# A change to a kernel

A Trainium2 kernel in raw Bass. Each change is traced through the code before it is run; then its result is given, and at the end why.

## The kernel

This version passes the check below. Parts that the changes do not touch are left out, as marked.

~~~python
import concourse.bass as bass
from concourse import mybir
from contextlib import ExitStack
def build_gnn(nc, x, src_cols, dst_cols, src_rows, dst_rows, edge_t, w1n, w1r, w2n, w2r, b1, b2,
              wab, wc, lb, gamma_beta, out, edges):
    F32, BF16, I32, I16 = mybir.dt.float32, mybir.dt.bfloat16, mybir.dt.int32, mybir.dt.int16
    ALU = mybir.AluOpType
    ACT = mybir.ActivationFunctionType
    AX = mybir.AxisListType
    ds = bass.ds
    P = 128
    NP, F = x.shape
    NT = NP // P
    NB = 7
    NI = NT // NB
    GT = 4
    GE = GT * P
    NG = edge_t.shape[0]
    TILES = NG * GT
    E = edges
    SL = 4
    ITER = NG // SL
    H2 = 2 * F
# ... lines 24 to 29 stand in the diff
    assert NI * NB == NT and ITER * SL == NG and NG % 4 == 0 and NT == ITER
    HALF = NG // 2
    ctx = ExitStack()
    with ctx:
        def sb(name, shape, dt=F32):
            return ctx.enter_context(nc.sbuf_tensor(name, shape, dt))
        def dram(name, shape, dt=F32):
            return nc.dram_tensor(name, shape, dt).ap()
        def sem(name):
            return ctx.enter_context(nc.semaphore(name))
        h_tab = [dram("h0_tab", (NP, F)), dram("h1_tab", (NP, F))]
        p_tab = dram("p_tab", (NP, H2))
        z_tab = dram("z_tab", (NG, P, 2 * GE))
        m_tab = dram("m_tab", (NG * GE, MW))
        win_tab = dram("win_tab", (NG,), I32)
        base_tab = dram("base_tab", (TILES * NT,))
        dst16_tab = dram("dst16_tab", (NG, GE), I16)
        X = sb("X", [P, NT, F])
        H = sb("H", [P, NT, F])
        Q = sb("Q", [P, 3, NT, H2], BF16)
        stats = sb("stats", [P, 2, NG, 6])
# ... lines 51 to 55 left out
        WAB = sb("WAB", [P, 2 * H2])
        WC = sb("WC", [P, H2])
# ... lines 58 to 62 left out
        upper = sb("upper", [P, F])
        upper_bf = sb("upper_bf", [P, F], BF16)
        ident = sb("ident", [P, F])
# ... lines 66 to 68 left out
        words = sb("words", [1, NG], I32)
        words2 = sb("words2", [1, NG], I32)
        inv_deg = sb("inv_deg", [P, NT])
        ones = sb("ones", [P, P])
# ... lines 73 to 76 left out
        q_space = Q[:].rearrange("p a b c -> p (a b c)").bitcast(F32)
        def carve(space, at, *shape, dt=F32):
            n = 1
            for d in shape:
                n *= d
            w = n if dt in (F32, I32) else n // 2
            assert at + w <= space.shape[1], (at, w)
            v = space[:, at:at + w]
            if dt != F32:
                v = v.bitcast(dt)
            if len(shape) == 2:
                v = v.rearrange("p (a b) -> p a b", a=shape[0])
            elif len(shape) == 3:
                v = v.rearrange("p (a b c) -> p a b c", a=shape[0], b=shape[1])
            return v, at + w
        AGG, _ = carve(arena, 0, NT, F + 1)
        qr, a = carve(arena, SL * GT * H2, 2, 3 * H2)
        p_s, a = carve(arena, NT * (F + 1), 2, NB * H2)
        ht, a = carve(arena, a, 2, NB * F)
        prow, a = carve(arena, 0, SL * GT, H2)
        ebuf, a = carve(arena, a, SL, GE)
        d16, a = carve(arena, a, SL, GE, dt=I16)
        oht, a = carve(arena, a, 2, GE, dt=BF16)
        zb, a = carve(arena, a, SL, 2 * GE)
        dr_i, a = carve(q_space, 0, 2, GE, dt=I32)
        dr16, a = carve(q_space, a, 2, GE, dt=I16)
        dst_i, a = carve(q_space, a, TILES, dt=I32)
        gmn_i, a = carve(q_space, a, 2, dt=I32)
        gmx_i, a = carve(q_space, a, 2, dt=I32)
# ... lines 106 to 113 stand in the diff
        ranked, a = carve(q_space, a, WT * NT)
        rank, a = carve(q_space, a, WT)
        hist, a = carve(q_space, a, TILES)
        brow, a = carve(q_space, a, WT * NT)
        hist_t, a = carve(q_space, a, TILES // KB * NT)
        base_s, a = carve(q_space, a, TILES // KB * NT)
# ... lines 120 to 127 stand in the diff
        msg_t, a = carve(q_space, a, 2, GE)
        mrow, a = carve(q_space, a, SL, GT, MW)
        mrow_in, a = carve(q_space, a, SL, GT, MW)
        shot, a = carve(q_space, a, 2, GE)
        MSUM, _ = carve(arena, 0, NT, F)
        outs, _ = carve(q_space, 0, 3, NB * F)
        PS = ctx.enter_context(nc.psum_tensor("PS", [P, 8, 512], F32))
        def pair_sums(bank, cols):
            return PS[:, ds(bank, 1), cols].rearrange("p a f -> p (a f)")
        def banks(n):
            return PS[:, n:n + 2, :].rearrange("p a b -> p (a b)")[:, 0:NB * F]
# ... lines 139 to 144 left out
        def ring(name, n):
            return [sem(f"{name}{k}") for k in range(n)]
# ... lines 147 to 152 left out
        in_idx, in_x, in_w = sem("in_idx"), ring("in_x", NI), sem("in_w")
        iota_done, consts = sem("iota_done"), sem("consts")
        natural_ready = sem("natural_ready")
        natural_stored, words_in = sem("natural_stored"), sem("words_in")
        wait_done = sem("wait_done")
        floats_ready = sem("floats_ready")
        chain = sem("dve_chain")
        srt_step = sem("sort_step")
        ln = Sems()
# ... lines 162 to 168 stand in the diff
            k.onehot_ready, k.sum_ready = sem(f"conv{c}_onehot_ready"), sem(f"conv{c}_sum_ready")
            k.sum_added = sem(f"conv{c}_sum_added")
            k.group_done = sem(f"conv{c}_group_done")
            conv.append(k)
            n = Sems()
            n.product = sem(f"node{c}_product")
            if c == 0:
# ... lines 176 to 179 left out
            n.root_staged, n.root_turned = sem(f"root{c}_staged"), sem(f"root{c}_turned")
            n.root_lhs, n.root_product, n.root_done = (
# ... lines 182 to 185 left out
        pq.p_ready, pq.p_stored = sem("pq_p_ready"), ring("pq_p_stored", 2)
        pq.part, pq.rest = ring("pq_part", 3), ring("pq_rest", 2)
        srt = Sems()
        srt.win_ready, srt.winhot_ready = sem("sort_win_ready"), sem("sort_winhot_ready")
        srt.hist_ready, srt.hist_taken = sem("sort_hist_ready"), sem("sort_hist_taken")
        srt.total_ready, srt.hist_turned = sem("sort_total_ready"), sem("sort_hist_turned")
        srt.hist_t_ready, srt.base_summed, srt.base_ready = (
            sem("sort_hist_t_ready"), sem("sort_base_summed"), sem("sort_base_ready"))
        srt.base_stored, srt.base_in = sem("sort_base_stored"), sem("sort_base_in")
        srt.passed_ready, srt.words_summed = sem("sort_passed_ready"), sem("sort_words_summed")
        srt.words_ready = sem("sort_words_ready")
        srt.ranked, srt.pos_ready = sem("sort_ranked"), sem("sort_pos_ready")
        p1 = Sems()
        p1.oht_ready, p1.oht_used, p1.z_ready = sem("pass1_oht_ready"), sem("pass1_oht_used"), sem("pass1_z_ready")
        p1.done, p1.stats_done = sem("pass1_done"), sem("pass1_stats_done")
        p1.edges_landed, p1.z_stored = ring("pass1_edges_landed", SL), ring("pass1_z_stored", SL)
        norm = Sems()
        norm.step, norm.var, norm.root = sem("norm_step"), sem("norm_var"), sem("norm_root")
        norm.ready = sem("norm_ready")
        ms = Sems()
        ms.z_in, ms.act_step, ms.dve_step = ring("msg_z_in", SL), sem("msg_act_step"), sem("msg_dve_step")
        ms.abs_ready, ms.ln_ready, ms.gate_ready = sem("msg_abs_ready"), sem("msg_ln_ready"), sem("msg_gate_ready")
        ms.soft_ready, ms.msg_t_ready, ms.turned = sem("msg_soft_ready"), sem("msg_t_ready"), sem("msg_turned")
        ms.row_ready, ms.scattered, ms.pads_zeroed = (
            sem("msg_row_ready"), ring("msg_scattered", SL), sem("msg_pads_zeroed"))
        sg = Sems()
        sg.row_in, sg.hot_ready, sg.sums_zeroed = ring("sum_row_in", SL), sem("sum_hot_ready"), sem("sum_zeroed")
        sg.sum_ready, sg.sum_added, sg.summed = sem("sum_ready"), sem("sum_added"), sem("sum_summed")
        fin = Sems()
        fin.turned, fin.added, fin.out = sem("fin_turned"), sem("fin_added"), ring("fin_out", 3)
        def stepper(eng, s, base=0):
            n = [0]
            def step(ins):
                n[0] += 1
                ins.then_inc(s, 1)
                eng.wait_ge(s, base + n[0])
            step.n = n
            return step
        def windows(eng, g, words=words):
            word = nc.values_load(words[0:1, ds(g, 1)], engines=(eng.engine,), min_val=0,
                                  max_val=64 * (NT - 1) + NT - 1,
                                  skip_runtime_bounds_check_because="src and dst lie in the padded nodes")
            return eng.snap(word // 64), eng.snap(word % 64 + 1)
        def window(w):
            return nc.s_assert_within(w, 0, NT - 1,
                                      skip_runtime_bounds_check_because="src and dst lie in the padded nodes")
# ... lines 232 to 237 stand in the diff
                for s in range(SL):
                    body(i, s)
            with eng.Fori(lead, ITER) as i:
                for s in range(SL):
                    body(i, s)
            for n in range(lag):
                body(ITER + n // SL, n % SL)
        def back(i, s, n):
            k = -((s - n) // SL)
            i, s = i - k if k else i, s - n + k * SL
            if isinstance(i, int) and not 0 <= i < ITER:
                return None
            return i, s
        def rows_of(tab, i):
            return tab[ds(i * (NB * P), NB * P), :].rearrange("(j p) f -> p j f", p=P)
        def sorted_rows(g):
            return m_tab[ds(g * GE, GE), :].rearrange("(t p) f -> p t f", p=P)
        def columns(tab, g):
            return tab[:, ds(g * GT, GT)]
        def row16(tab, g):
            return tab[ds(g, 1), :].to_broadcast([P, GE])
        def square(tab, g):
            return tab[ds(g, 1)].rearrange("a p e -> (a p) e")
# ... lines 261 to 267 left out
        def pq_bank(c, half):
            b = 2 + 3 * (c % 2)
            return PS[:, b:b + pq_tiles(c)[1], half * H2:(half + 1) * H2]
# ... lines 271 to 273 left out
        def q_rest(c):
            return qr[:, c % 2, 0:pq_tiles(c)[1] * H2].rearrange("p (a b) -> p a b", b=H2)
        def all_stored(eng, ring):
            for q in range(len(ring)):
                eng.wait_ge(ring[q], 16 * len(range(q, NI, len(ring))))
        block = ctx.enter_context(nc.Block())
        @block.sync
        def _(sp):
            for i in range(NI):
                sp.dma_start(X[:, i * NB:(i + 1) * NB, :], rows_of(x, i)).then_inc(in_x[i], 16)
# ... lines 284 to 294 left out
            store_h(ln.source, ln, h_tab[0])
# ... lines 296 to 301 left out
            def load_base(i):
                sp.dma_start(brow[0:1, :], base_tab[ds(i * (WT * NT), WT * NT)].rearrange("(a b) -> a b", a=1)
# ... lines 304 to 309 left out
            with sp.Fori(0, ITER - 1) as i:
                sp.wait_ge(srt.ranked, i + 1)
                load_base(i + 1)
            for i in range(NI):
                sp.wait_ge(pq.p_ready, len(SUBS) * (i + 1))
                sp.dma_start(rows_of(p_tab, i), p_s[:, i % 2, :].rearrange("p (j f) -> p j f", f=H2)
                             ).then_inc(pq.p_stored[i % 2], 16)
            def load_edges(g, s):
                sp.dma_start(ebuf[:, s, :], square(edge_t, g)).then_inc(p1.edges_landed[s], 16)
                sp.dma_start(d16[:, s, :], row16(dst16_tab, g)).then_inc(p1.edges_landed[s], 16)
# ... lines 320 to 323 left out
            def edges_in_z_out(i, s):
                g = i * SL + s
                if not (isinstance(i, int) and i == ITER - 1):
                    sp.wait_ge(p1.done, g + SL + 1)
                    load_edges(g + SL, s)
                sp.wait_ge(p1.z_ready, g + SL + 1)
                sp.dma_start(square(z_tab, g), zb[:, s, :]).then_inc(p1.z_stored[s], 16)
            with sp.Fori(0, ITER - 1) as i:
                for s in range(SL):
                    edges_in_z_out(i, s)
            for s in range(SL):
                edges_in_z_out(ITER - 1, s)
            for s in range(SL):
                sp.wait_ge(p1.z_stored[s], 16 * ITER)
            sp.wait_ge(p1.done, NG + SL)
            with sp.Fori(0, ITER) as i:
# ... lines 340 to 343 left out
            for s in range(SL):
                sp.wait_ge(ms.scattered[s], 16 * GT * ITER)
            for s in range(SL):
                sp.dma_start(mrow_in[:, s], sorted_rows(s)).then_inc(sg.row_in[s], 16)
            with sp.Fori(0, ITER - 1) as i:
# ... lines 349 to 357 left out
        @block.gpsimd
        def _(pool):
            nc.gpsimd.iota(iota_i[:], pattern=[[1, F]], base=0, channel_multiplier=0).then_inc(iota_done, 1)
            nc.gpsimd.iota(win_i[:, 0, :], pattern=[[-P, NT]], base=0, channel_multiplier=0).then_inc(iota_done, 1)
            nc.gpsimd.iota(win_i[:, 1, :], pattern=[[P, NT]], base=0, channel_multiplier=1).then_inc(iota_done, 1)
            nc.gpsimd.iota(group_at_i, pattern=[[GE, NG]], base=0, channel_multiplier=0).then_inc(iota_done, 1)
# ... lines 364 to 389 stand in the diff
            for g in range(NG):
                s = g % SL
                pool.wait_ge(ms.row_ready, g + 3)
                for k in range(GT):
                    t = g * GT + k
                    nc.gpsimd.indirect_dma_start(m_tab, bass.IndirectOffsetOnAxis(pos_i[:, t:t + 1], 0),
                                                 mrow[:, s, k, :], None).then_inc(ms.scattered[s], 16)
                if g == 0:
                    pool.wait_ge(p1.stats_done, NG)
                    for q in range(SL):
                        pool.wait_ge(p1.z_stored[q], 16 * ITER)
                    nc.gpsimd.memset(MSUM.rearrange("p a b -> p (a b)"), 0.0).then_inc(sg.sums_zeroed, 1)
        @block.scalar
        def _(act):
            def squares(k):
# ... lines 405 to 410 left out
                nc.scalar.activation(stat[:, 3, :], stat[:, 2, :], ACT.Sqrt).then_inc(k.root, 1)
            squares(ln)
            for c in range(2):
                k, n = conv[c], node[c]
                if c == 0:
                    act.wait_ge(in_idx, 48)
                    nc.scalar.copy(dr16[0:HALF], dr_i[0:HALF]).then_inc(natural_ready, 1)
                    nc.scalar.copy(src_f[:], src_i[:])
# ... lines 419 to 438 stand in the diff
                        nc.scalar.activation(node_tiles(H, i), o_s[:, i % 2, :], ACT.Relu).then_inc(n.h_ready, 1)
                else:
                    squares(n)
            def turned_h(i):
                act.wait_ge(pq.turned, i + 1)
                if i >= 2:
                    act.wait_ge(pq.product, len(SUBS) * (i - 1))
                nc.scalar.copy(ht[:, i % 2, :], banks(0)).then_inc(pq.evicted, 1)
            def second_part(c):
                act.wait_ge(pq.rest[0], c + 1)
                nc.scalar.copy(q_part(c, 1), q_rest(c)).then_inc(pq.part[1], 1)
            turned_h(0)
            for c in range(CH):
# ... lines 452 to 455 left out
                nc.scalar.copy(p_s[:, i % 2, j0 * H2:j1 * H2].rearrange("p (j f) -> p j f", f=H2), pq_bank(c, 0)
                               ).then_inc(pq.p_ready, 1)
                nc.scalar.copy(q_part(c, 0), pq_bank(c, 1)).then_inc(pq.part[0], 1)
# ... lines 459 to 463 left out
            def evict(i, s):
                g = i * SL + s
                act.wait_ge(p1.done, g + SL + 1)
                if not (isinstance(i, int) and i == 0):
                    act.wait_ge(p1.z_stored[s], i * 16)
                    act.wait_ge(p1.stats_done, g - SL + 1)
                for h in range(2):
                    ins = nc.scalar.activation(zb[:, s, h * GE:(h + 1) * GE], PS[:, 2 * s + h, :], ACT.Identity,
                                               bias=LB[:, h:h + 1])
                ins.then_inc(p1.z_ready, 1)
            all_stored(act, pq.p_stored)
            act.wait_ge(pq.part[2], CH)
            act.sem_inc(p1.z_ready, SL)
# ... lines 477 to 485 left out
            def gate(i, s):
                g = i * SL + s
                act.wait_ge(ms.soft_ready, g + SL + 1)
                nc.scalar.activation(soft[:, s, 0:GE], soft[:, s, 0:GE], ACT.Exp, scale=-1.0
                                     ).then_inc(ms.gate_ready, 1)
            def take_rows(i, s):
                g, q = i * SL + s, s % 2
                act.wait_ge(ms.turned, g + 3)
                if not (isinstance(i, int) and i == 0):
                    act.wait_ge(ms.scattered[s], i * (16 * GT))
                nc.scalar.copy(mrow[:, s, :, 0:F], PS[:, 2 + q, :].rearrange("p (a b) -> p a b", b=F))
                nc.scalar.copy(mrow[:, s, :, F:F + 1].rearrange("p a b -> p (a b)"), columns(src_f, g)
# ... lines 498 to 506 left out
            act.sem_inc(ms.row_ready, 2)
            in_turn(act, 3, pass2)
        @block.vector
        def _(dve):
            v = nc.vector
            step = stepper(dve, chain)
            dve.wait_ge(iota_done, 4)
            step(v.tensor_copy(iota[:], iota_i[:]))
            step(v.tensor_copy(wneg[:], win_i[:, 0, :]))
            step(v.tensor_copy(wpos[:], win_i[:, 1, :]))
            step(v.tensor_scalar(ident[:], iota[:], wpos[:, 0:1], None, ALU.is_equal))
            step(v.tensor_copy(group_at, group_at_i))
            step(v.tensor_scalar(upper[:], iota[:], wpos[:, 0:1], None, ALU.is_gt))
            v.tensor_copy(upper_bf[:], upper[:]).then_inc(consts, 1)
            def inverse_root(step, var, root, inv, tmp):
                step(v.reciprocal(inv, root))
                step(v.tensor_tensor(tmp, inv, inv, ALU.mult))
                step(v.tensor_tensor(tmp, tmp, var, ALU.mult))
                step(v.tensor_scalar(tmp, tmp, -0.5, 1.5, ALU.mult, ALU.add))
                step(v.tensor_tensor(inv, inv, tmp, ALU.mult))
            def row_sum(i):
                return v.tensor_reduce(stat[:, 0, i * NB:(i + 1) * NB], X[:, i * NB:(i + 1) * NB, :], AX.X, ALU.add)
            def layer_norm(k, out_ready):
                step(v.tensor_scalar(stat[:, 1, :], stat[:, 0, :], -1.0 / F, None, ALU.mult))
                for i in range(NI + 1):
                    if i < NI:
                        t = slice(i * NB, (i + 1) * NB)
                        v.tensor_tensor(H[:, t, :], X[:, t, :], bc(stat[:, 1, t], F), ALU.add).then_inc(k.centred, 1)
                    if i >= 1:
                        dve.wait_ge(k.squared, i)
                        v.tensor_reduce(stat[:, 0, (i - 1) * NB:i * NB], as_tiles(o_s[:, (i - 1) % 2, :]), AX.X, ALU.add
                                        ).then_inc(k.squares_used, 1)
                dve.wait_ge(k.squares_used, NI)
                v.tensor_scalar(stat[:, 2, :], stat[:, 0, :], 1.0 / F, EPS, ALU.mult, ALU.add).then_inc(k.var, 1)
                dve.wait_ge(k.root, 1)
                inverse_root(step, stat[:, 2, :], stat[:, 3, :], stat[:, 4, :], stat[:, 5, :])
                for i in range(NI):
                    t = slice(i * NB, (i + 1) * NB)
                    v.scalar_tensor_tensor(H[:, t, :], H[:, t, :], 0.0, bc(stat[:, 4, t], F), ALU.max, ALU.mult
                                           ).then_inc(out_ready, 1)
                    yield i
            for i in range(NI):
                dve.wait_ge(in_x[i], 16)
                step(row_sum(i))
# ... lines 551 to 554 left out
            step(v.tensor_reduce(gmn_i[0:HALF], d, AX.X, ALU.min))
            step(v.tensor_reduce(gmx_i[0:HALF], d, AX.X, ALU.max))
            step(v.tensor_scalar(gmn_i[0:HALF], gmn_i[0:HALF], 7, None, ALU.logical_shift_right))
            step(v.tensor_scalar(gmx_i[0:HALF], gmx_i[0:HALF], 7, None, ALU.logical_shift_right))
            v.scalar_tensor_tensor(gw_i[0:HALF], gmn_i[0:HALF], 64.0, gmx_i[0:HALF], ALU.mult, ALU.add
                                   ).then_inc(natural_ready, 1)
            def add_sums(k, n, w):
                dve.wait_ge(k.sum_ready, n)
# ... lines 563 to 578 stand in the diff
            def place_by_rank(i):
                dve.wait_ge(srt.ranked, i + 1)
                at = dve.snap(i * 3)
                v.tensor_tensor(ranked.rearrange("p (h b) -> p h b", h=2), PS[:, 4:6, 0:WT * NT // 2],
                                winhot.rearrange("p (h a) b -> p h (a b)", h=2), ALU.mult).then_inc(srt_step, 1)
                dve.wait_ge(srt_step, at + 1)
                v.tensor_reduce(rank, ranked.rearrange("p (a b) -> p a b", b=NT), AX.X, ALU.add).then_inc(srt_step, 1)
                dve.wait_ge(srt_step, at + 2)
                v.tensor_copy(pos_i[:, ds(i * WT, WT)], rank).then_inc(srt_step, 1)
                dve.wait_ge(srt_step, at + 3)
                dve.sem_inc(srt.pos_ready, 1)
            def sort_tables():
                dve.wait_ge(srt.hist_taken, ITER + 1)
                step(v.tensor_reduce(total[0:NT, 0:1], hist[0:NT, :], AX.X, ALU.add))
                v.tensor_scalar(total_rep[0:NT, :], ones[0:NT, 0:KB], total[0:NT, 0:1], None, ALU.mult
# ... lines 594 to 600 stand in the diff
                step(v.tensor_scalar(passed[0:NT, 1, :], group_at[0:NT, :], total[0:NT, 3:4], None, ALU.is_ge))
                v.tensor_tensor(passed[0:NT, 0, :], passed[0:NT, 0, :], passed[0:NT, 1, :], ALU.add
                                ).then_inc(srt.passed_ready, 1)
# ... lines 604 to 610 stand in the diff
            step(v.tensor_scalar(pos_i[:], src_i[:], 7, None, ALU.logical_shift_right))
            v.tensor_copy(src_win, pos_i[:]).then_inc(srt.win_ready, 1)
            dve.wait_ge(srt.win_ready, 1)
            for c in range(2):
# ... lines 615 to 638 stand in the diff
                    step(v.reciprocal(inv_deg[:], stat[:, 0, :]))
                def combine(i):
                    t = slice(i * NB, (i + 1) * NB)
                    dve.wait_ge(n.product, i + 1)
                    if c == 0 and i >= 2:
                        dve.wait_ge(n.h_ready, i - 1)
                    o = as_tiles(o_s[:, i % 2, :])
                    step(v.tensor_tensor(o, as_tiles(banks(4 + i % 2 * 2)), bc(inv_deg[:, t], F), ALU.mult))
                    if c == 0:
                        v.tensor_tensor(o, o, H[:, t, :], ALU.add).then_inc(n.source, 1)
                    else:
                        v.tensor_tensor(X[:, t, :], o, X[:, t, :], ALU.add).then_inc(n.x_ready, 1)
                        dve.wait_ge(n.x_ready, i + 1)
                        step(row_sum(i))
# ... lines 653 to 673 left out
            def onehot_by_window(i, s, pair):
                lo, hi = windows(dve, i * SL + s)
                dve.wait_ge(p1.edges_landed[s], i * 32 + 32)
                with dve.Fori(lo, hi) as w:
                    m, w = tick(dve, pair), window(w)
                    dve.wait_ge(p1.oht_used, m)
                    v.tensor_scalar(oht[:, ds(m % 2, 1), :].rearrange("p a e -> p (a e)"), d16[:, s, :],
                                    wpos[:, ds(w, 1)], None, ALU.is_equal).then_inc(p1.oht_ready, 1)
            def count_z(g, s, valid=GE):
                dve.wait_ge(p1.z_ready, g + SL + 1)
                for h in range(2):
                    ins = v.bn_stats(stats[:, h, ds(g, 1), :].rearrange("p a b -> p (a b)"),
                                     zb[:, s, h * GE:h * GE + valid])
                ins.then_inc(p1.stats_done, 1)
            dve.wait_ge(pq.part[2], CH)
            all_stored(dve, pq.p_stored)
            pair = dve.alloc_register("dve_pair2")
            dve.reg_mov(pair, 0)
            def pass1(i, s):
                if back(i, s, 0):
                    onehot_by_window(i, s, pair)
                at = back(i, s, 1)
                if at:
                    g = at[0] * SL + at[1]
                    count_z(g, at[1], E - g * GE if isinstance(g, int) and g == NG - 1 else GE)
                if s == SL - 1 and not (isinstance(i, int) and i == ITER):
# ... lines 700 to 702 left out
            dve.wait_ge(p1.stats_done, NG)
# ... lines 704 to 707 left out
            v.tensor_scalar(bn[:, 4:6], mv[:, 1, :], EPS, None, ALU.add).then_inc(norm.var, 1)
# ... lines 709 to 715 left out
            def take_z(i, s):
# ... lines 717 to 722 left out
                v.tensor_scalar(zin[:, s, GE:2 * GE], zin[:, s, GE:2 * GE], bn[:, 9:10], bn[:, 11:12],
                                ALU.mult, ALU.add).then_inc(ms.dve_step, 1)
# ... lines 725 to 732 left out
            def message(i, s):
# ... lines 734 to 736 left out
                v.tensor_tensor(msg_t[:, q, :], soft[:, s, 0:GE], soft[:, s, GE:2 * GE], ALU.mult
# ... lines 738 to 744 left out
            dve.sem_inc(ms.soft_ready, SL)
            in_turn(dve, 2, pass2)
            pair, before = dve.alloc_register("dve_pair3"), dve.alloc_register("dve_before3")
            dve.reg_mov(pair, 0)
            dve.reg_mov(before, 0)
            def add_sum(n):
                dve.wait_ge(sg.sum_ready, n)
                dve.wait_ge(sg.sum_added, n)
                a = MSUM[:, ds(dve.snap(before, min_val=0, max_val=NT - 1), 1), :].rearrange("p a b -> p (a b)")
                v.tensor_tensor(a, a, pair_sums((n + 1) % 2, slice(0, F)), ALU.add).then_inc(sg.sum_added, 1)
            dve.wait_ge(sg.sums_zeroed, 1)
            dve.sem_inc(sg.sum_added, 1)
            v.memset(PS[:, 0, 0:F], 0.0).then_inc(sg.sum_ready, 1)
            with dve.Fori(0, ITER) as i:
                for s in range(SL):
                    lo, hi = windows(dve, i * SL + s, words2)
                    dve.wait_ge(sg.row_in[s], i * 16 + 16)
                    src = mrow_in[:, s, :, F:F + 1].rearrange("p a b -> p (a b)")
                    with dve.Fori(lo, hi) as w:
                        n, w = tick(dve, pair), window(w)
                        v.scalar_tensor_tensor(shot[:, ds(n % 2, 1), :].rearrange("p a (t b) -> p (a t) b", b=P),
                                               bc(src, P), wneg[:, ds(w, 1)], rep(iota[:], GT),
                                               ALU.add, ALU.is_equal).then_inc(sg.hot_ready, 1)
                        add_sum(n)
                        dve.reg_mov(before, w)
            add_sum(tick(dve, pair))
            for i in range(NI):
# ... lines 772 to 774 left out
                v.tensor_tensor(outs[:, i % 3, :], banks(4 + i % 2 * 2), node_tiles(X, i), ALU.add
                                ).then_inc(fin.added, 1)
        @block.tensor
        def _(pe):
            mm, turn = nc.tensor.matmul, nc.tensor.transpose
# ... lines 780 to 783 left out
            def place(b, j):
                return PS[:, b + j // 4, (j % 4) * F:(j % 4 + 1) * F]
            for c in range(2):
                k, n = conv[c], node[c]
                pair = pe.alloc_register(f"pe_pair{c}")
                pe.reg_mov(pair, 0)
                wn, wr, b = (W1N, W1R, B1) if c == 0 else (W2N, W2R, B2)
                pe.sem_inc(n.root_turned, 1)
                if c == 1:
                    pe.wait_ge(srt.total_ready, 1)
# ... lines 794 to 800 stand in the diff
                       rep(upper[0:NT, 0:NT], blocks), start=True, stop=False, skip_group_check=True)
                    mm(PS[0:KB, 5, 0:blocks * NT], upper[0:KB, 0:KB], hist_t[0:KB, :], start=False, stop=False,
                       skip_group_check=True)
                    for blk in range(blocks - 1):
                        rest = blocks - 1 - blk
                        ins = mm(PS[0:KB, 5, (blk + 1) * NT:blocks * NT].rearrange("p (k w) -> p k w", w=NT),
                                 ones[0:KB, 0:KB], rep(hist_t[0:KB, blk * NT:(blk + 1) * NT], rest),
# ... lines 808 to 831 stand in the diff
                        mm(PS[:, 7, 0:1], ones_bf[:], ones_bf[:, 0:1], start=True, stop=True).then_inc(k.group_done, 1)
                        if s == 1:
                            pe.wait_ge(srt.winhot_ready, i + (1 + c * ITER))
                            if c == 0:
                                for t in range(WT):
                                    ins = mm(PS[0:NT, 5, t:t + 1], winhot[:, t, :], ones_bf[:, 0:1],
                                             start=True, stop=True)
                                ins.then_inc(srt.hist_ready, 1)
                            else:
                                pe.wait_ge(srt.base_in, i * 16 + 16)
                                for h in range(2):
                                    cols = WT * NT // 2
                                    mm(PS[:, 4 + h, 0:cols], upper_bf[:],
                                       winhot.rearrange("p (h a) b -> p h (a b)", h=2)[:, h, :], start=True, stop=False)
                                    ins = mm(PS[:, 4 + h, 0:cols], ones[0:1, :], brow[0:1, h * cols:(h + 1) * cols],
                                             start=False, stop=True)
# ... lines 848 to 864 stand in the diff
                    pe.wait_ge(srt.pos_ready, ITER)
                for i in range(NI):
                    if i >= 2:
                        pe.wait_ge(node[0].source if c == 0 else node[1].x_ready, i - 1)
                    for j in range(NB):
                        ins = mm(place(4 + i % 2 * 2, j), AGG[:, i * NB + j, 0:F], wn[:], start=True, stop=True)
                    ins.then_inc(n.product, 1)
            def turn_h(i):
# ... lines 873 to 875 left out
                for j in range(NB):
                    ins = turn(place(0, j), H[:, i * NB + j, :], ident[:])
                ins.then_inc(pq.turned, 1)
            turn_h(0)
            for c in range(CH):
# ... lines 881 to 886 left out
                for j in range(j0, j1):
                    bank = PS[:, 2 + 3 * (c % 2) + j - j0, :]
                    ins = mm(bank, ht[:, i % 2, j * F:(j + 1) * F], WAB[:], start=True, stop=True)
                ins.then_inc(pq.product, 1)
            pe.wait_ge(pq.part[2], CH)
            pe.sem_inc(p1.done, SL)
            pe.sem_inc(p1.oht_used, 2)
            pair = pe.alloc_register("pe_pair2")
            pe.reg_mov(pair, 0)
            with pe.Fori(0, ITER) as i:
                for s in range(SL):
                    g = i * SL + s
                    lo, hi = windows(pe, g)
                    pe.wait_ge(p1.edges_landed[s], i * 32 + 32)
                    pe.wait_ge(p1.z_ready, g + 1)
                    for h in range(2):
                        mm(PS[:, 2 * s + h, :], WC[:, h * F:(h + 1) * F], ebuf[:, s, :], start=True, stop=False,
                           skip_group_check=True)
                    with pe.Fori(lo, hi) as w:
                        m, w = tick(pe, pair), window(w)
                        pe.wait_ge(p1.oht_ready, m)
                        hot = oht[:, ds(m % 2, 1), :].rearrange("p a e -> p (a e)")
                        for h in range(2):
                            for j in range(3):
                                part = Q[:, j, ds(w, 1), h * F:(h + 1) * F].rearrange("p a b -> p (a b)")
# ... lines 912 to 918 stand in the diff
                                     prow[:, s * GT + t, h * F:(h + 1) * F], ident[:], start=False, stop=t == GT - 1,
                                     skip_group_check=True)
                    ins.then_inc(p1.done, 1)
            def turn_msg(i, s):
                g, q = i * SL + s, s % 2
                pe.wait_ge(ms.msg_t_ready, g + 1)
                pe.wait_ge(ms.row_ready, g + 1)
                for t in range(GT):
                    ins = turn(PS[:, 2 + q, t * P:(t + 1) * P], msg_t[:, q, t * P:(t + 1) * P], ident[:])
                ins.then_inc(ms.turned, 1)
            pe.wait_ge(norm.ready, 1)
            pe.sem_inc(ms.turned, 2)
            in_turn(pe, 0, turn_msg)
            pair = pe.alloc_register("pe_pair3")
            pe.reg_mov(pair, 0)
            with pe.Fori(0, ITER) as i:
                for s in range(SL):
                    lo, hi = windows(pe, i * SL + s, words2)
                    with pe.Fori(lo, hi):
                        m = tick(pe, pair)
                        pe.wait_ge(sg.hot_ready, m)
                        pe.wait_ge(sg.sum_added, m)
                        for t in range(GT):
                            hot = shot[:, ds(m % 2, 1), t * P:(t + 1) * P].rearrange("p a e -> p (a e)")
                            ins = mm(pair_sums(m % 2, slice(0, F)), mrow_in[:, s, t, 0:F], hot,
                                     start=t == 0, stop=t == GT - 1)
                        ins.then_inc(sg.sum_ready, 1)
                    mm(PS[:, 7, 0:1], ones_bf[:], ones_bf[:, 0:1], start=True, stop=True).then_inc(sg.summed, 1)
            pe.wait_ge(sg.sum_added, pe.snap(tick(pe, pair) + 1))
            for i in range(NI):
                if i >= 2:
                    pe.wait_ge(fin.added, i - 1)
                for j in range(NB):
                    ins = turn(place(4 + i % 2 * 2, j), MSUM[:, i * NB + j, :], ident[:])
                ins.then_inc(fin.turned, 1)
def kernel(x, src, dst, edge_attr_128, L0_gnn_W1_nbr, L0_gnn_W1_root, L0_gnn_b1, L0_gnn_W2_nbr,
# ... lines 955 to 959 left out
    P, GE = 128, 512
    N, F = x.shape
    E = src.shape[0]
    NP = -(-N // P) * P
    NG = -(-E // GE)
    EP = NG * GE
# ... lines 966 to 972 left out
    arrays = {
        "x": padded(x, NP, 0),
        "src_cols": c(sp.reshape(EP // P, P).T), "dst_cols": c(dp.reshape(EP // P, P).T),
        "src_rows": sp.reshape(NG, GE), "dst_rows": dp.reshape(NG, GE),
        "edge_t": c(padded(edge_attr_128, EP, 0).reshape(NG, GE, F).transpose(0, 2, 1)),
# ... lines 978 to 991 left out
~~~

## The check

Each version is built for the chip and then run in the instruction-level simulator with its race detector on. The run must end, and the outputs must be finite and agree with the reference within bounds. A version can fail by a data race, a semaphore race, a deadlock, NaN or inf, wrong values, a read of memory that it has not written, or a refusal by the build. The simulator fills memory that was never written with NaN and refuses most reads of bytes that still belong to an earlier tile.

## Change 1, to the kernel above

~~~diff
--- before.py
+++ after.py
@@ -24,6 +24,8 @@
     MW = F + 4
     WT = 16
     KB = 112
+    CR = 8
+    CS = 4
     EPS = 1e-5
     SUBS = [(0, 3), (3, 5), (5, 7)]
     CH = len(SUBS) * NI
@@ -106,8 +108,8 @@
         gw_i, a = carve(q_space, a, 2, dt=I32)
         group_at_i, a = carve(q_space, a, NG, dt=I32)
         group_at, a = carve(q_space, a, NG)
-        rows, a = carve(q_space, a, SL * GT, F)
-        onehot, a = carve(q_space, a, 2, GE)
+        rows, a = carve(q_space, a, CR * GT, F)
+        onehot, a = carve(q_space, a, CS, GE)
         hs, a = carve(q_space, a, F)
         hst, a = carve(q_space, a, F)
         winhot, a = carve(q_space, a, WT, NT, dt=BF16)
@@ -120,8 +122,8 @@
         total, a = carve(q_space, a, 4)
         total_rep, a = carve(q_space, a, KB)
         passed, a = carve(q_space, a, 2, NG)
-        stat, a = carve(q_space, a, 6, NT)
         o_s, a = carve(q_space, a, 2, NB * F)
+        stat, a = carve(q_space, max(a, 3 * NT * F - 6 * NT), 6, NT)
         src_win = stats[:].rearrange("p a b c -> p (a b c)")[:, 0:TILES]
         zin, a = carve(q_space, 0, SL, 2 * GE)
         soft, a = carve(q_space, a, SL, 2 * GE)
@@ -162,7 +164,7 @@
         table_sems(ln, "ln")
         norm_sems(ln, "ln")
         agg_zeroed = sem("agg_zeroed")
-        rows_landed = ring("rows_landed", SL)
+        rows_landed, p_landed = ring("rows_landed", CR), ring("p_landed", SL)
         conv, node = [], []
         for c in range(2):
             k = Sems()
@@ -232,6 +234,11 @@
         def tick(eng, reg):
             eng.reg_add(reg, reg, 1)
             return eng.snap(reg, min_val=1, max_val=NG * NT)
+        def in_pairs(eng, body):
+            with eng.Fori(0, ITER // 2) as d:
+                for p in range(2):
+                    body(d * 2 + p, p, d)
+            body(ITER - 1, 0, ITER // 2)
         def in_turn(eng, lag, body):
             lead = max(1, -(-lag // SL))
             for i in range(lead):
@@ -364,26 +371,26 @@
             nc.gpsimd.memset(ones[:], 1.0)
             nc.gpsimd.memset(ones_bf[:], 1.0)
             nc.gpsimd.memset(AGG, 0.0).then_inc(agg_zeroed, 1)
-            def gather_all(n, table, buf, width, freed, before):
+            def gather_all(table, buf, width, slots, landed, freed, before):
                 for g in range(NG):
-                    s = g % SL
-                    if g >= SL:
-                        pool.wait_ge(freed, before + g - SL + 1)
+                    s = g % slots
+                    if g >= slots:
+                        pool.wait_ge(freed, before + g - slots + 1)
                         pool.sem_inc(wait_done, 1)
                     for k in range(GT):
                         t = g * GT + k
                         nc.gpsimd.indirect_dma_start(buf[:, s * GT + k, 0:width], None, table,
                                                      bass.IndirectOffsetOnAxis(src_i[:, t:t + 1], 0)
-                                                     ).then_inc(rows_landed[s], 16)
+                                                     ).then_inc(landed[s], 16)
             pool.wait_ge(in_idx, 48)
             pool.wait_ge(ln.stored, 16 * NI)
-            gather_all(0, h_tab[0], rows, F, conv[0].group_done, 0)
+            gather_all(h_tab[0], rows, F, CR, rows_landed, conv[0].group_done, 0)
             pool.wait_ge(node[0].h_ready, NI)
             nc.gpsimd.memset(AGG, 0.0).then_inc(agg_zeroed, 1)
             pool.wait_ge(node[0].stored, 16 * NI)
-            gather_all(1, h_tab[1], rows, F, conv[1].group_done, 0)
+            gather_all(h_tab[1], rows, F, CR, rows_landed, conv[1].group_done, 0)
             all_stored(pool, pq.p_stored)
-            gather_all(2, p_tab, prow, H2, p1.done, SL)
+            gather_all(p_tab, prow, H2, SL, p_landed, p1.done, SL)
             pool.wait_ge(p1.done, NG + SL)
             nc.gpsimd.memset(mrow[:, :, :, F:MW].rearrange("p a b c -> p (a b) c"), 0.0).then_inc(ms.pads_zeroed, 1)
             pool.wait_ge(srt.pos_ready, ITER)
@@ -419,20 +426,21 @@
                     nc.scalar.copy(dst_f[:], dst_i).then_inc(floats_ready, 1)
                 if c == 0:
                     act.sem_inc(srt.hist_taken, 1)
+                act.sem_inc(n.root_done, 1)
                 with act.Fori(0, ITER) as i:
                     act.wait_ge(n.root_turned, i + 1)
                     act.sem_inc(wait_done, 1)
                     nc.scalar.copy(hs, H[:, ds(i, 1), :].rearrange("p a f -> p (a f)")
                                    ).then_inc(n.root_staged, 1)
                     act.wait_ge(n.root_turned, i + 2)
-                    nc.scalar.copy(hst, PS[:, 2, 0:F]).then_inc(n.root_lhs, 1)
+                    nc.scalar.copy(hst, PS[:, 6, 0:F]).then_inc(n.root_lhs, 1)
                     if c == 0:
                         act.wait_ge(srt.hist_ready, i + 1)
                         nc.scalar.copy(hist[0:NT, ds(i * WT, WT)], PS[0:NT, 5, 0:WT]).then_inc(srt.hist_taken, 1)
                     act.wait_ge(n.root_product, i + 1)
                     act.sem_inc(wait_done, 1)
                     nc.scalar.copy((H if c == 0 else X)[:, ds(i, 1), :].rearrange("p a f -> p (a f)"),
-                                   PS[:, 3, 0:F]).then_inc(n.root_done, 1)
+                                   PS[:, 6, F:2 * F]).then_inc(n.root_done, 1)
                 if c == 0:
                     for i in range(NI):
                         act.wait_ge(n.source, i + 1)
@@ -563,16 +571,22 @@
                 dve.wait_ge(k.sum_added, n)
                 cols = slice(0, F + 1) if k is conv[0] else slice(0, F)
                 a = AGG[:, ds(w, 1), cols].rearrange("p a b -> p (a b)")
-                v.tensor_tensor(a, a, pair_sums((n + 1) % 2, cols), ALU.add).then_inc(k.sum_added, 1)
-            def sum_by_window(k, g, pair, before):
+                v.tensor_tensor(a, a, pair_sums((n + 1) % CS, cols), ALU.add).then_inc(k.sum_added, 1)
+            def oldest(past):
+                return dve.snap(past[-1], min_val=0, max_val=NT - 1)
+            def shift(past):
+                for q in range(CS - 2, 0, -1):
+                    dve.reg_mov(past[q], past[q - 1])
+            def sum_by_window(k, g, pair, past):
                 lo, hi = windows(dve, g)
                 with dve.Fori(lo, hi) as w:
                     n, w = tick(dve, pair), window(w)
-                    v.scalar_tensor_tensor(onehot[:, ds(n % 2, 1), :].rearrange("p a (t b) -> p (a t) b", b=P),
+                    v.scalar_tensor_tensor(onehot[:, ds(n % CS, 1), :].rearrange("p a (t b) -> p (a t) b", b=P),
                                            bc(dst_f[:, ds(g * GT, GT)], P), wneg[:, ds(w, 1)],
                                            rep(iota[:], GT), ALU.add, ALU.is_equal).then_inc(k.onehot_ready, 1)
-                    add_sums(k, n, dve.snap(before, min_val=0, max_val=NT - 1))
-                    dve.reg_mov(before, w)
+                    add_sums(k, n, oldest(past))
+                    shift(past)
+                    dve.reg_mov(past[0], w)
             def window_hot(i):
                 v.tensor_tensor(winhot, bc(src_win[:, ds(i * WT, WT)], NT), rep(iota[:, 0:NT], WT), ALU.is_equal
                                 ).then_inc(srt.winhot_ready, 1)
@@ -594,7 +608,7 @@
                                 ).then_inc(srt.total_ready, 1)
                 dve.wait_ge(srt.hist_turned, 1)
                 v.tensor_copy(hist_t[0:KB, :], PS[0:KB, 4, 0:TILES // KB * NT]).then_inc(srt.hist_t_ready, 1)
-                step(v.tensor_copy(total[0:NT, 1:2], PS[0:NT, 6, 0:1]))
+                step(v.tensor_copy(total[0:NT, 1:2], PS[0:NT, 1, 0:1]))
                 step(v.tensor_tensor(total[0:NT, 2:3], total[0:NT, 1:2], total[0:NT, 0:1], ALU.add))
                 step(v.tensor_scalar(total[0:NT, 3:4], total[0:NT, 1:2], 1.0 - GE, None, ALU.add))
                 step(v.tensor_scalar(passed[0:NT, 0, :], group_at[0:NT, :], total[0:NT, 2:3], 64.0, ALU.is_ge, ALU.mult))
@@ -604,7 +618,7 @@
                 dve.wait_ge(srt.base_summed, 1)
                 v.tensor_copy(base_s[0:KB, :], PS[0:KB, 5, 0:TILES // KB * NT]).then_inc(srt.base_ready, 1)
                 dve.wait_ge(srt.words_summed, 1)
-                v.tensor_scalar(words2[:], PS[0:1, 6, 0:NG], -1.0, None, ALU.add).then_inc(srt.words_ready, 1)
+                v.tensor_scalar(words2[:], PS[0:1, 1, 0:NG], -1.0, None, ALU.add).then_inc(srt.words_ready, 1)
             dve.wait_ge(natural_stored, 32)
             dve.wait_ge(words_in, 16)
             dve.wait_ge(floats_ready, 1)
@@ -615,24 +629,31 @@
                 k, n = conv[c], node[c]
                 dve.wait_ge(agg_zeroed, c + 1)
                 dve.sem_inc(k.sum_added, 1)
-                pair, before = dve.alloc_register(f"dve_pair{c}"), dve.alloc_register(f"dve_before{c}")
+                pair = dve.alloc_register(f"dve_pair{c}")
+                past = [dve.alloc_register(f"dve_before{c}_{q}") for q in range(CS - 1)]
                 dve.reg_mov(pair, 0)
-                dve.reg_mov(before, 0)
-                v.memset(PS[:, 0, 0:F + 1], 0.0).then_inc(k.sum_ready, 1)
+                for q in past:
+                    dve.reg_mov(q, 0)
+                for q in range(1, CS):
+                    v.memset(PS[:, (q + 1) % CS, 0:F + 1], 0.0).then_inc(k.sum_ready, 1)
                 if c == 1:
                     sort_tables()
-                with dve.Fori(0, ITER) as i:
+                def pair_sums_of(i, p, d):
                     for s in range(SL):
-                        sum_by_window(k, i * SL + s, pair, before)
+                        sum_by_window(k, i * SL + s, pair, past)
                         if s == 0:
                             if c == 0:
                                 dve.wait_ge(srt.hist_taken, i + 1)
                             window_hot(i)
                         if s == 2 and c == 1:
                             place_by_rank(i)
-                add_sums(k, tick(dve, pair), dve.snap(before, min_val=0, max_val=NT - 1))
+                with dve.Fori(0, ITER) as i:
+                    pair_sums_of(i, 0, i)
+                for q in range(CS - 1):
+                    add_sums(k, tick(dve, pair), oldest(past))
+                    shift(past)
                 dve.wait_ge(k.sum_added, tick(dve, pair))
-                dve.wait_ge(n.root_done, NT)
+                dve.wait_ge(n.root_done, NT + 1)
                 if c == 0:
                     deg = AGG[:, :, F:F + 1].rearrange("p a b -> p (a b)")
                     step(v.tensor_scalar(stat[:, 0, :], deg, 1.0, None, ALU.max))
@@ -794,7 +815,7 @@
                     blocks = TILES // KB
                     for blk in range(blocks):
                         turn(PS[0:KB, 4, blk * NT:(blk + 1) * NT], hist[0:NT, blk * KB:(blk + 1) * KB], ident[0:NT, 0:NT])
-                    mm(PS[0:NT, 6, 0:1], upper[0:NT, 0:NT], total[0:NT, 0:1], start=True, stop=True
+                    mm(PS[0:NT, 1, 0:1], upper[0:NT, 0:NT], total[0:NT, 0:1], start=True, stop=True
                        ).then_inc(srt.hist_turned, 1)
                     pe.wait_ge(srt.hist_t_ready, 1)
                     mm(PS[0:KB, 5, 0:blocks * NT].rearrange("p (k w) -> p k w", w=NT), total_rep[0:NT, :],
@@ -808,24 +829,25 @@
                                  start=False, stop=rest == 1, skip_group_check=True)
                     ins.then_inc(srt.base_summed, 1)
                     pe.wait_ge(srt.passed_ready, 1)
-                    mm(PS[0:1, 6, 0:NG], ones[0:NT, 0:1], passed[0:NT, 0, :], start=True, stop=True
+                    mm(PS[0:1, 1, 0:NG], ones[0:NT, 0:1], passed[0:NT, 0, :], start=True, stop=True
                        ).then_inc(srt.words_summed, 1)
-                with pe.Fori(0, ITER) as i:
+                def groups_of(i, p, d):
                     for s in range(SL):
                         lo, hi = windows(pe, i * SL + s)
-                        pe.wait_ge(rows_landed[s], i * (16 * GT) + 16 * GT * (c * ITER + 1))
+                        q = p * SL + s
+                        pe.wait_ge(rows_landed[q], d * (16 * GT) + 16 * GT * (c * len(range(q, NG, CR)) + 1))
                         with pe.Fori(lo, hi):
                             m = tick(pe, pair)
                             pe.wait_ge(k.onehot_ready, m)
                             pe.wait_ge(k.sum_added, m)
-                            hot = onehot[:, ds(m % 2, 1), :].rearrange("p a e -> p (a e)")
+                            hot = onehot[:, ds(m % CS, 1), :].rearrange("p a e -> p (a e)")
                             for t in range(GT):
-                                ins = mm(pair_sums(m % 2, slice(0, F)), rows[:, s * GT + t, :],
+                                ins = mm(pair_sums(m % CS, slice(0, F)), rows[:, q * GT + t, :],
                                          hot[:, t * P:(t + 1) * P], start=t == 0, stop=t == GT - 1,
                                          skip_group_check=True)
                             high = hot.bitcast(BF16).rearrange("p (e k) -> p e k", k=2)
                             for t in range(GT if c == 0 else 0):
-                                ins = mm(pair_sums(m % 2, slice(F, F + 1)),
+                                ins = mm(pair_sums(m % CS, slice(F, F + 1)),
                                          high[:, t * P:(t + 1) * P, 1:2].rearrange("p e k -> p (e k)"),
                                          ones_bf[:, 0:1], start=t == 0, stop=t == GT - 1, skip_group_check=True)
                             ins.then_inc(k.sum_ready, 1)
@@ -848,17 +870,21 @@
                                 ins.then_inc(srt.ranked, 1)
                         if s == 0:
                             pe.wait_ge(n.root_staged, i + 1)
-                            turn(PS[:, 2, 0:F], hs, ident[:]).then_inc(n.root_turned, 1)
+                            pe.wait_ge(n.root_done, i + 1)
+                            turn(PS[:, 6, 0:F], hs, ident[:]).then_inc(n.root_turned, 1)
                         elif s == 2:
                             pe.wait_ge(n.root_lhs, i + 1)
-                            mm(PS[:, 3, 0:F], hst, wr[:], start=True, stop=False)
-                            ins = mm(PS[:, 3, 0:F], ones[0:1, :], b[0:1, :], start=False, stop=c == 0)
+                            mm(PS[:, 6, F:2 * F], hst, wr[:], start=True, stop=False)
+                            ins = mm(PS[:, 6, F:2 * F], ones[0:1, :], b[0:1, :], start=False, stop=c == 0)
                             if c == 1:
-                                ins = mm(PS[:, 3, 0:F], ident[:], X[:, ds(i, 1), :].rearrange("p a f -> p (a f)"),
+                                ins = mm(PS[:, 6, F:2 * F], ident[:], X[:, ds(i, 1), :].rearrange("p a f -> p (a f)"),
                                          start=False, stop=True)
                             ins.then_inc(n.root_product, 1)
-                tick(pe, pair)
+                in_pairs(pe, groups_of)
+                for q in range(CS - 1):
+                    tick(pe, pair)
                 pe.wait_ge(k.sum_added, tick(pe, pair))
+                pe.wait_ge(n.root_done, NT + 1)
                 if c == 0:
                     pe.wait_ge(srt.hist_taken, ITER + 1)
                 else:
@@ -912,7 +938,7 @@
                                 ins = mm(PS[:, 2 * s + h, :], part, hot, start=False, stop=False,
                                          skip_group_check=True)
                         ins.then_inc(p1.oht_used, 1)
-                    pe.wait_ge(rows_landed[s], i * (16 * GT) + 16 * GT * (2 * ITER + 1))
+                    pe.wait_ge(p_landed[s], i * (16 * GT) + 16 * GT)
                     for t in range(GT):
                         for h in range(2):
                             ins = mm(PS[:, 2 * s + h, t * P:(t + 1) * P],
~~~

### Trace

1. Hunks in order.
- Constants: `CR = 8` row slots, `CS = 4` onehot and PSUM slots.
- q_space: `rows` and `onehot` double; `o_s` moves before `stat`; `stat` goes to the end.
- `rows_landed` becomes 8 semaphores; `p_landed` is a new ring of 4.
- `in_pairs` is a new PE loop helper.
- `gather_all` takes slots and semaphores.
- ACT: initial `root_done` increment; root tiles read from bank 6 (columns 0:F and F:2F).
- DVE: sums at `(n + 1) % CS`, three `past` registers, three memsets, drain of three.
- Sort scratch moves from bank 6 to bank 1.
- PE: row slot `q`, bank `m % CS`, bank 6 for root, new `root_done` waits, `p_landed` in pass 1.

2. Shapes. NT, ITER and NG are not printed as numbers. The asserts give NT = 7·NI, ITER = NT, NG = 4·NT. `PS[0:KB, 4, 0:TILES // KB * NT]` limits NI·NT to 512. Trying NT = 49: ITER 49, NG 196, TILES 784. `in_pairs` needs an odd ITER: with 49, d = 0..23 covers i = 0..47 and the last call is body(48, 0, 24). An even ITER would add a second visit to ITER-1. NT = 56 would put X, H, Q and AGG at 143360 + 28896 bytes, with pq staging (21504), `stats` and tables above 200 KiB; 49 is the consistent size, though not printed.

3. Does q_space hold the new carve? It has 3·NT·F = 18816 words. Running sum: dr_i 1024, dr16 to 1536, dst_i to 2320, gmn/gmx/gw to 2326, group_at pair to 2718, rows to 6814, onehot to 8862, hs/hst to 9118, winhot to 9510, ranked 10294, rank 10310, hist 11094, brow 11878, hist_t 12221, base_s 12564, total and total_rep 12680, passed 13072, o_s 14864. `stat` starts at max(14864, 18522) and ends at 18816 exactly. The assert holds.

4. Does moving `stat` and `o_s` collide with Q in the second layer norm? The generator reads `bc(stat[:, 4, t], F)` chunk by chunk, so Q writes may overlap it. Words 18522 onward are Q[:, 2] tiles 46 to 48, all in chunk 6. Those are written only after `turn_h` of chunk 6, which needs H chunk 6, the last reader of `stat`. `o_s` (13072..14864) is Q[:, 2] tiles 4 to 18, written early, yet all its reads finish before `dve.wait_ge(k.root, 1)`. The exact waits in `turn_h` are left out, but the data dependency runs through H.

5. Row slots. g = 4i + s with i = 2d + p gives g % 8 = 4p + s = `q`. Slots 0..3 get 25 groups per conv, 4..7 get 24, as `len(range(q, NG, CR))` states. c=0, d=0: wait 64. c=0, i=48: 24·64 + 64 = 1600 = 25 groups. c=1, q=0, d=0: 64·26; q=5: 64·25. Each matches. Reuse: group g waits for `group_done` of g - 7, so group g - 8 has been read. Only one group per semaphore is in flight. The second conv starts after `node[0].h_ready`, past every conv 0 read. `p_landed[s]` starts at zero and pass 1 waits 64(i + 1): correct.

6. Sum ring. Memsets for q = 1, 2, 3 zero banks 2, 3, 0 and raise `sum_ready` to 3. Add n = 1, 2, 3 reads banks 2, 3, 0; n = 4 reads bank 1 and waits for 4 = three memsets plus product 1. In general add n takes product n - 3, whose bank (n - 3) % 4 equals (n + 1) % 4. PE product m waits for `sum_added` ≥ m, so add m - 1, the previous reader of bank m % 4, is done. While add n runs, PE can be at n, n-1 or n-2, in other banks. No bank conflict. The memset increments precede any PE increment through onehot 1, so no wait is ambiguous.

7. Onehot slot: onehot n overwrites slot of n - 4; DVE has passed add n - 1, which waited for `sum_ready` n - 1, that is product n - 4. Free.

8. Which window does add n use? At trip n `past` holds w(n-1), w(n-2), w(n-3), and `past[-1]` is w(n-3). `shift` moves from the top down before `past[0]` is set. First three adds put zeros into window 0. Drain: ticks N+1..N+3 add products N-2, N-1, N, each with a shift. Both engines then wait for N + 4; `sum_added` is 1 + N + 3. Equal.

9. Bank 6. PE: `pe.wait_ge(n.root_done, i + 1)` before the turn; i = 0 is met by ACT's `sem_inc`, i = 1 needs ACT's copy of trip 0. ACT's read of 0:F ends at `root_lhs`, which PE awaits before writing F:2F; `start=True` there clears bits in the whole bank, but the turned data is already copied. ACT's second read follows `root_product`. Node products use banks 4 to 7; the added `pe.wait_ge(n.root_done, NT + 1)` covers 1 + 49 increments. Could conv 1's first turn hit DVE's combine of conv 0? PE waits for `total_ready`, which DVE sends after combine. Ordered.

10. Bank 1 in the sort. The conv 1 memsets miss bank 1. PE's first write waits for `total_ready`, after conv 0's adds. The second waits for `passed_ready`, after DVE copied `total[0:NT, 1:2]`. Product 1 of conv 1 writes bank 1 after onehot 1, issued behind the `words2` read on DVE's queue, which the Trainium skill's PSUM page calls strict FIFO; completion order there rests on the in-order pipeline, with its flush between DVE operations.

11. Deadlock? DVE's `place_by_rank(i)` needs PE through group (i, 1); the onehots and adds for those are issued already. The root wait at s = 0 needs only ACT's previous trip, fed by s = 0 and s = 2 of that trip, and in conv 0 by s = 1 too. No cycle. The register and semaphore growth (four registers, eight semaphores) cannot be totalled from the printed lines, but is small against the 256 semaphores on the core, of which some are reserved.

12. Weighing: no fault found. The riskiest new access is bank 1 shared by sort scratch and product 1, closed by `pe.wait_ge(k.onehot_ready, m)`; next is the odd ITER, fixed by the shapes. The forecast is a pass.

Verdict before the run: it passes the check (chance of passing: 86 in 100).

### Result

The version passed the check. It also gave the right result on a Trainium2 chip.

## Why change 1 passed

A near version failed with a data race:

~~~text
PsumBankConflict: PSUM bank conflict (core 0): PE WRITE(PS) and the earlier Activation READ(PS) both use PSUM bank 6, partitions 0-31, and nothing orders them: the earlier instruction is Activation instruction #207 and engine PE is only synchronized with Activation instructions through #206.
Prior Instruction I-11201 : ACT TensorCopy out=[dt.float32@H_set:R[Activation_tmp_11183][[6272, 128], [1, 128]]] in=[dt.float32@PS_set+3200:[[4096, 128], [1, 128]]]  update:S[root0_done]++1
[cut]
~~~

From that version to this one:

~~~diff
--- before.py
+++ after.py
@@ -123,6 +123,6 @@
         total_rep, a = carve(q_space, a, KB)
         passed, a = carve(q_space, a, 2, NG)
-        stat, a = carve(q_space, a, 6, NT)
         o_s, a = carve(q_space, a, 2, NB * F)
+        stat, a = carve(q_space, max(a, 3 * NT * F - 6 * NT), 6, NT)
         src_win = stats[:].rearrange("p a b c -> p (a b c)")[:, 0:TILES]
         zin, a = carve(q_space, 0, SL, 2 * GE)
@@ -427,4 +427,5 @@
                 if c == 0:
                     act.sem_inc(srt.hist_taken, 1)
+                act.sem_inc(n.root_done, 1)
                 with act.Fori(0, ITER) as i:
                     act.wait_ge(n.root_turned, i + 1)
@@ -653,5 +654,5 @@
                     shift(past)
                 dve.wait_ge(k.sum_added, tick(dve, pair))
-                dve.wait_ge(n.root_done, NT)
+                dve.wait_ge(n.root_done, NT + 1)
                 if c == 0:
                     deg = AGG[:, :, F:F + 1].rearrange("p a b -> p (a b)")
@@ -870,4 +871,5 @@
                         if s == 0:
                             pe.wait_ge(n.root_staged, i + 1)
+                            pe.wait_ge(n.root_done, i + 1)
                             turn(PS[:, 6, 0:F], hs, ident[:]).then_inc(n.root_turned, 1)
                         elif s == 2:
@@ -883,4 +885,5 @@
                     tick(pe, pair)
                 pe.wait_ge(k.sum_added, tick(pe, pair))
+                pe.wait_ge(n.root_done, NT + 1)
                 if c == 0:
                     pe.wait_ge(srt.hist_taken, ITER + 1)
~~~

Moving the root tiles into bank 6 puts them among the banks of the node product. After the group loop, PE writes `place(4 + i % 2 * 2, j)`, and at i = 1 that begins in bank 6. The line that keeps this right is `pe.wait_ge(n.root_done, NT + 1)`, counting ACT's initial `act.sem_inc(n.root_done, 1)` and 49 copies.

The message fits that place. The earlier read is at `PS_set+3200` = 6·512 + 128, the columns `F:2F`; it writes H and raises `root0_done`. The H stride 6272 = 49·128 gives NT = 49. PE is ordered only through #206. In a trip of conv 0, ACT's `hist` copy comes just before the root copy. So `pe.wait_ge(srt.hist_taken, ITER + 1)` covers the last `hist` copy and leaves the last root copy, #207, open. The PE instruction is not named. The next trip's turn already waits for `root_staged`, raised after the root copy; among the printed lines that leaves the node product at i = 1, the first write to bank 6 after the last root copy.

In the earlier passing kernel the root tiles sat in banks 2 and 3, outside the node product's banks. The rule, that two engines must not touch one bank and quadrant unordered, is in the message and in the Trainium skill's PSUM page.

The trace in hindsight. The forecast was right. Step 9 decided it: it names the node products in banks 4 to 7 and the added wait for 1 + 49 increments, the place where the near version broke. Step 12 nevertheless ranks bank 1 as the riskiest access.



Step 2 chose NT = 49 by trial; the stride 6272 in the message confirms it. Step 4 leaned on the waits of `turn_h`, which are left out, and step 10 on pipeline order in DVE. The pass supports both for the simulator, and the chip gave the right result. Whether the in-loop `pe.wait_ge(n.root_done, i + 1)` is needed on its own was not run. The diff from the near version also moves `stat`, which lies in SBUF and has no part in this message; whether its earlier place would have failed was not shown.

To carry over. When a PSUM tile moves to another bank, list every later access to that bank by another engine, reads included and the code after the loop too, and check that its wait covers the last trip's read rather than an earlier instruction of the same engine.
